# A change to a kernel

A Trainium2 kernel in raw Bass. Each change is traced through the code before it is run; then its result is given, and at the end why.

## The inputs

From the reference program:

~~~python
kernel_name = 'mk_cond_seq_d4_seqx_r4_8f9353'
~~~

The reference program's inputs, by name, type and shape:

~~~text
x: float32 [8, 512, 256]
cond_2048: float32 [8, 512]
itok_S_0_1023: int32 [512]
mask_BxSx1_fk1: float32 [8, 512, 1]
mask_BxS_ff1: float32 [8, 512]
L0_cond_ln_w: float32 [256]
L0_cond_ln_b: float32 [256]
L0_cond_Wq: float32 [256, 256]
L0_cond_bq: float32 [256]
L0_cond_Wk: float32 [256, 256]
L0_cond_bk: float32 [256]
L0_cond_Wv: float32 [256, 256]
L0_cond_bv: float32 [256]
L0_cond_W_emb: float32 [512, 512]
L0_cond_b_emb: float32 [512]
L0_cond_ln2_w: float32 [256]
L0_cond_ln2_b: float32 [256]
L0_cond_W_out: float32 [256, 256]
L0_cond_b_out: float32 [256]
L1_cond_ln_g: float32 [256]
L1_cond_ln_b: float32 [256]
L1_cond_ada_w: float32 [768, 512]
L1_cond_ada_b: float32 [768]
L1_cond_in_proj_w: float32 [1024, 256]
L1_cond_conv_w: float32 [512, 4]
L1_cond_conv_b: float32 [512]
L1_cond_x_proj_w: float32 [96, 512]
L1_cond_dt_proj_w: float32 [512, 64]
L1_cond_dt_proj_b: float32 [512]
L1_cond_A_log: float32 [512, 16]
L1_cond_D_param: float32 [512]
L1_cond_out_proj_w: float32 [256, 512]
L2_cond_norm_w: float32 [256]
L2_cond_norm_b: float32 [256]
L2_cond_q_w: float32 [256, 256]
L2_cond_q_b: float32 [256]
L2_cond_k_w: float32 [256, 256]
L2_cond_k_b: float32 [256]
L2_cond_v_w: float32 [256, 256]
L2_cond_v_b: float32 [256]
L2_cond_emb_w: float32 [512, 512]
L2_cond_emb_b: float32 [512]
L2_cond_sb_norm_w: float32 [256]
L2_cond_sb_norm_b: float32 [256]
L2_cond_out_w: float32 [256, 256]
L2_cond_out_b: float32 [256]
L3_cond_W_ada: float32 [512, 768]
L3_cond_b_ada: float32 [768]
L3_cond_gamma: float32 [256]
L3_cond_beta: float32 [256]
L3_cond_W_in: float32 [256, 1024]
L3_cond_conv_w: float32 [512, 1, 4]
L3_cond_conv_b: float32 [512]
L3_cond_W_xp: float32 [512, 96]
L3_cond_W_dt: float32 [64, 512]
L3_cond_b_dt: float32 [512]
L3_cond_A_log: float32 [512, 16]
L3_cond_D_param: float32 [512]
L3_cond_W_out: float32 [512, 256]
~~~

## The kernel

This version passes the check below. Parts that the changes do not touch are left out, as marked.

~~~python
from contextlib import ExitStack
import numpy as np
import concourse.bass as bass
from concourse import mybir
F32 = mybir.dt.float32
I32 = mybir.dt.int32
BF16 = mybir.dt.bfloat16
ALU = mybir.AluOpType
ACT = mybir.ActivationFunctionType
AX = mybir.AxisListType
P = 128
B, T, D = 8, 512, 256
TB = T // P
DH = D // P
TE = 512
KE = TE // P
H0 = 8
W0 = D // H0
H2 = 16
W2 = D // H2
DI = 512
JB = DI // P
N = 16
R = 64
XD = R + 2 * N
# ... lines 26 to 31 stand in the diff
    [("L0_ln_w", DH), ("L0_ln_b", DH), ("L0_ln2_w", DH), ("L0_ln2_b", DH), ("L0_scale_b", DH), ("L0_shift_b", DH),
     ("L2_ln_w", DH), ("L2_ln_b", DH), ("L2_ln2_w", DH), ("L2_ln2_b", DH), ("L2_scale_b", DH), ("L2_shift_b", DH),
     ("L2_q_bias", DH), ("L2_k_bias", DH)]
    + [(f"L{l}_{n}", c) for l in (1, 3) for n, c in (
        ("ln_w", DH), ("ln_b", DH), ("shift_b", DH), ("scale_b", DH), ("conv_b", JB), ("dt_b", JB),
        ("D", JB), ("conv_w", JB * TAPS), ("A_log", JB * N))]
):
    VEC_LAYOUT[_name] = (_at, _n)
    _at += _n
NVEC = _at
ROWS = ["L0_bq", "L0_bk", "L0_bv", "L0_b_out", "L2_bv", "L2_b_out", "L1_gate_b", "L3_gate_b"]
COND_AT = {"L0": 0, "L2": 2 * D, "L1": 4 * D, "L3": 7 * D}
COND_W = 10 * D
STYLE = ("L0", "L1", "L2", "L3")
def vec(tile, name):
    a, n = VEC_LAYOUT[name]
    return tile[:, a:a + n]
class Chain:
    def __init__(self, eng, sem, per, b):
        self.eng, self.sem, self.per, self.base, self.n = eng, sem, per, b * per, 0
    def link(self, ins):
        ins.then_inc(self.sem, 1)
        self.n += 1
        self.eng.wait_ge(self.sem, self.base + self.n)
    def end(self):
        assert self.n == self.per, (self.n, self.per)
class Semaphores:
    def __init__(self, nc, ctx):
        self.nc, self.ctx, self.all = nc, ctx, []
    def __call__(self, name):
        self.all.append(self.ctx.enter_context(self.nc.semaphore(name)))
        return self.all[-1]
    def clear(self, name):
        with self.nc.Block(name) as block:
            @block.sync
            def _(sp):
                for s in self.all:
                    sp.sem_clear(s)
def linear_attention(nc, io, keep):
    with ExitStack() as ctx:
        sb = lambda name, shape: ctx.enter_context(nc.sbuf_tensor("l0_" + name, shape, F32))
        sems = Semaphores(nc, ctx)
        sem = lambda name: sems("l0_" + name)
        pb = lambda name: ctx.enter_context(nc.psum_tensor("l0_" + name, [P, 2, T], F32))
        vecs, ident, ones, eps, coef = (keep[k] for k in ("vecs", "ident", "ones", "eps", "coef"))
        hb = lambda name, shape: ctx.enter_context(nc.sbuf_tensor("l0_" + name, shape, BF16))
        row_stack, ones_b, k_left, k_right = hb("row_stack", [3, 4 * D]), hb("ones_b", [6, P]), hb("k_left", [6, D]), hb("k_right", [6, B, T])
        rows, row_rest, row_parts = sb("rows", [4, D]), sb("row_rest", [4, D]), hb("row_parts", [4, 3, D])
        mask_rest, mask_parts = sb("mask_rest", [B, T]), hb("mask_parts", [B, 3, T])
        cond_t, silu_c, cond_w = sb("cond_t", [P, KE, B]), sb("silu_c", [P, KE, B]), sb("cond_w", [P, KE, COND_W])
        cond_rows = sb("cond_rows", [B, 4, 2 * D])
        gate_b, one_b, gates = sb("gate_b", [1, 2 * D]), sb("one_b", [1, B]), sb("gates", [B, 2, D])
        raw, bias2 = sb("raw", [P, 4, 2 * DH, B]), sb("bias2", [P, 4, 2 * DH, B])
        w = sb("w", [P, DH, 4 * D])
        wq, wk, wv, wo = (w[:, :, i * D:(i + 1) * D] for i in range(4))
        mask_t = sb("mask_t", [P, B, TB])
        heads = sb("heads", [P, P])
        x_in = sb("x_in", [P, 2, TB, D])
        xn = sb("xn", [P, TB, D])
        xnT = sb("xnT", [P, DH, T])
        stats, moments, rstd = sb("stats", [P, TB, 6]), sb("moments", [P, TB, 2]), sb("rstd", [P, TB])
        stats2, moments2, rstd2 = sb("stats2", [P, TB, 6]), sb("moments2", [P, TB, 2]), sb("rstd2", [P, TB])
        q = sb("q", [P, TB * D])
        q_max, q_sum = sb("q_max", [P, TB * H0]), sb("q_sum", [P, TB * H0])
        k_exp = sb("k_exp", [P, DH, T])
        k_max, k_sum = sb("k_max", [P, DH]), sb("k_sum", [P, DH])
        k_tok = sb("k_tok", [P, TB, D])
        v = sb("v", [P, TB, D])
        qT = sb("qT", [P, DH, T])
        att = sb("att", [P, DH, P])
        yn = sb("yn", [P, TB, D])
        hT = sb("hT", [P, DH, T])
        res = sb("res", [P, 2, TB, D])
        ps_t, ps_q, ps_k, ps_v = pb("ps_t"), pb("ps_q"), pb("ps_k"), pb("ps_v")
# ... lines 106 to 139 left out
        with nc.Block("layer0") as block:
            @block.sync
            def _(sp):
                sp.dma_start(rows[:], io["rows"][:, 0:4 * D].rearrange("o (r d) -> (o r) d", d=D)).then_inc(rows_in, 16)
                sp.dma_start(x_in[:, 0, :, :], io["x"][0:T, :].rearrange("(k p) d -> p k d", p=P)).then_inc(x_ld[0], 16)
                sp.dma_start(vecs[:], io["vecs"]).then_inc(vecs_in, 16)
# ... lines 146 to 204 left out
            def _(dve):
# ... lines 206 to 225 left out
                def coefs(chain, name):
                    l = STYLE.index(name)
                    two = "2" if name in ("L0", "L2") else ""
                    bias, sbias = vec(vecs, name + "_scale_b"), vec(vecs, name + "_shift_b")
                    w, bb = vec(vecs, f"{name}_ln{two}_w"), vec(vecs, f"{name}_ln{two}_b")
                    v = turned_bank(name).rearrange("p (q b) -> p q b", b=B)
                    for h in range(DH):
                        last = dve.tensor_scalar(raw[:, l, h, :], v[:, h, :], bias[:, h:h + 1], 1.0, ALU.add, ALU.add)
                    chain.link(last)
                    for h in range(DH):
                        dve.tensor_scalar(raw[:, l, DH + h, :], v[:, DH + h, :], sbias[:, h:h + 1], None, ALU.add)
# ... lines 237 to 239 left out
                    for h in range(DH):
                        last = dve.tensor_tensor(coef[:, l, 1, h, :], bias2[:, l, h, :], raw[:, l, DH + h, :], ALU.add)
# ... lines 242 to 272 left out
                def result(b, p):
                    dve.wait_ge(o_mm, b + 1)
                    dve.wait_ge(res_free, b + 1)
                    dve.tensor_tensor(res[:, p, :, :].rearrange("p k d -> p (k d)"), ps_v[:].rearrange("p a c -> p (a c)"),
                                      x_in[:, p, :, :].rearrange("p k d -> p (k d)"), ALU.add).then_inc(res_ok, 1)
                def body(b, p, has_prev, has_next, loads):
# ... lines 279 to 295 left out
                    dve.tensor_reduce(q_sum[:], q3, AX.X, ALU.add).then_inc(qsum_ok, 1)
# ... lines 297 to 327 left out
            def _(act):
# ... lines 329 to 335 left out
                def ln_rstd(b, mom, mom_ok, out, step, ok):
# ... lines 337 to 339 left out
                    act.activation(out[:], out[:], ACT.Exp, scale=-0.5).then_inc(ok, 1)
                def silu(b):
                    act.wait_ge(yn_tr, b + 1)
                    for h in range(DH):
                        last = act.activation(hT[:, h, :], ps_t[:, h, :], ACT.Silu, scale=coef[:, 0, 0, h, bass.ds(b, 1)],
# ... lines 345 to 347 left out
                def body(b, p, has_prev, has_next):
# ... lines 349 to 351 left out
                    for h in range(DH):
                        last = act.activation(xnT[:, h, :], ps_t[:, h, :], ACT.Identity, scale=vec(vecs, "L0_ln_w")[:, h:h + 1],
                                              bias=vec(vecs, "L0_ln_b")[:, h:h + 1])
# ... lines 355 to 360 left out
                    act.activation(q[:], q[:], ACT.Exp).then_inc(q_exp, 1)
# ... lines 362 to 364 left out
                    for h in range(DH):
                        last = act.activation(k_exp[:, h, :], ps_k[:, h, :], ACT.Exp, bias=k_max[:, h:h + 1], accum_out=k_sum[:, h:h + 1])
# ... lines 367 to 374 left out
                    for t in range(TB):
                        last = act.activation(v[:, t, :], vv[:, t, :], ACT.Copy, scale=mask_t[:, bass.ds(b, 1), t])
# ... lines 377 to 392 left out
            def _(pe):
# ... lines 394 to 420 left out
                def project(bank, src, weight, bias):
                    for a in range(2):
                        pe.matmul(bank[:, a, :].rearrange("p (i d) -> p i d", d=D), ones_b[0:3, :], bias, start=True, stop=False, skip_group_check=True)
                        for i in range(2):
                            t = 2 * a + i
                            for k in range(DH):
                                last = pe.matmul(bank[:, a, i * D:(i + 1) * D], src[:, k, t * P:(t + 1) * P], weight[:, k, :], start=False,
# ... lines 428 to 517 left out
def mamba(nc, io, keep, layer, src, dst, gathered):
    pre = f"l{layer}_"
    L = f"L{layer}"
    li = STYLE.index(L)
    with ExitStack() as ctx:
# ... lines 523 to 525 left out
        vecs, ident, eps, coef = (keep[k] for k in ("vecs", "ident", "eps", "coef"))
# ... lines 527 to 533 left out
        work = sb("work", [P, JB, T])
# ... lines 535 to 537 left out
        dt_in = conv_in[:, :, TAPS - 1:]
# ... lines 539 to 564 left out
        dt_mm, dti_ok, ln_ok, dt_ok, du_ok, duT_tr, duT_ok = (
            sem("dt_mm"), sem("dti"), sem("ln"), sem("dt"), sem("du"), sem("duT_tr"), sem("duT"))
# ... lines 567 to 572 left out
        gate_ld, prep_v, ln_step, dt_exp, a_ok, dtr_ok, shift_ok, diag_ok, st_ok = (
            sem("gate_ld"), sem("prep_v"), sem("ln_step"), sem("dt_exp"), sem("a_ok"), sem("dtr"), sem("shift"), sem("diag_d"), sem("st"))
# ... lines 575 to 581 left out
        def bank(b, use, i=0):
            if not first(b):
                return misc[:]
            if use in ("x", "dt", "du"):
                return ps_y[:, i, :]
            if use == "xn":
                return ps_dbu[:, i, :]
            if use == "z":
                return (ps_dbu[:, 2, :], misc[:], ps_dbu[:, 0, :], ps_dbu[:, 1, :])[i]
            return ps_dbu[:, 2, :] if use == "xd" else misc[:]
# ... lines 592 to 600 left out
        with nc.Block(f"layer{layer}") as block:
            @block.sync
            def _(sp):
# ... lines 604 to 641 left out
                            y_store(b - 1, 1 - p, tp)
                    if has_prep:
                        sp.wait_ge(c_st, b * 16 + 32)
                        c_load(b + 1, 1 - p, 0)
                    if has_post:
                        out(b - 1)
                    if has_prep:
                        c_load(b + 1, 1 - p, 1)
                    gate_load(b, p)
                def y_store(b, p, tp):
                    sp.wait_ge(og_ok, b * OUT_PARTS + tp + 1)
                    sp.dma_start(y_dram[p][tp * 2 * P:(tp + 1) * 2 * P, :].rearrange("(k p) d -> p k d", p=P), og[:, tp, :, :]).then_inc(y_st, 16)
                sp.sem_inc(stored, 16)
                sp.sem_inc(y_st, 16)
                load_x(0)
                for tile, name in ((w_in, "w_in"), (w_x, "w_x"), (w_dt, "w_dt"), (w_out, "w_out")):
                    sp.dma_start(tile[:], io[f"{L}_{name}"]).then_inc(w_ld, 16)
                load_x(1)
                c_out(0, 0)
                sp.wait_ge(c_st, 16)
                c_load(0, 0, 0)
                c_load(0, 0, 1)
                batches(sp, body)
                res_load(B - 1)
                if gathered:
                    for tp in range(OUT_PARTS):
                        y_store(B - 1, (B - 1) % 2, tp)
                out(B - 1)
                sp.wait_ge(stored, 16 * B + 16)
            @block.scalar
            def _(act):
                act.preload_act_table_set(EXP_LN)
                act.activation(a_neg[:], vec(vecs, L + "_A_log"), ACT.Exp).then_inc(a_exp_ok, 1)
                act.wait_ge(a_ok, 1)
                def ln_rstd(b):
                    act.wait_ge(mom_ok, b + 1)
                    act.activation(rstd[:], moments[:, :, 1], ACT.Ln, bias=eps[:]).then_inc(ln_step, 1)
                    act.wait_ge(ln_step, b * 2 + 1)
                    act.activation(rstd[:], rstd[:], ACT.Exp, scale=-0.5).then_inc(ln_step, 1)
                    act.wait_ge(ln_step, b * 2 + 2)
                    act.activation(neg_rstd[:], rstd[:], ACT.Copy, scale=-1.0).then_inc(rstd_ok, 1)
                def ln_apply(b, part):
                    if part == 0:
                        act.wait_ge(shift_ok, b + 1)
                    for t in (2 * part, 2 * part + 1):
                        last = act.activation(x_in[:, t, :], x_in[:, t, :], ACT.Identity, scale=rstd[:, t:t + 1], bias=shift[:, t:t + 1])
                    if part:
                        last.then_inc(xn_ok, 1)
                def mod(b, half):
                    act.wait_ge(xn_tr, b * DH + half + 1)
                    act.activation(modT[:, half, :], bank(b, "xn", half), ACT.Identity, scale=coef[:, li, 0, half, bass.ds(b, 1)],
                                   bias=coef[:, li, 1, half, bass.ds(b, 1)]).then_inc(mod_ok, 1)
                def x_part(b, j):
                    act.wait_ge(in_mm, b * JB + j + 1)
                    act.activation(conv_in[:, j, TAPS - 1:], bank(b, "x", j), ACT.Copy).then_inc(xc_ok, 1)
                def z_part(b, p, t):
                    act.wait_ge(z_mm, b * TB + t + 1)
                    if t == 0:
                        if not early(b):
                            act.wait_ge(y_ok, b * JB - JB)
                    act.activation(z[:, p, t, :], bank(b, "z", t), ACT.Copy).then_inc(z_ok, 1)
                def silu_u(b):
                    act.wait_ge(conv_ok, b * JB + JB)
                    if not first(b):
                        act.wait_ge(sum_ok, b * UNITS - UNITS + JB + H_RING)
                    act.activation(u[:], work[:], ACT.Silu).then_inc(u_ok, 1)
                def silu_z(b, p):
                    act.wait_ge(z_ok, b * TB + TB)
                    act.activation(z[:, p, :, :], z[:, p, :, :], ACT.Silu).then_inc(zs_ok, 1)
                def turned(b, j):
                    act.wait_ge(y_tr, b * JB + j + 1)
                    act.activation(y[:, j, :], misc[:], ACT.Copy).then_inc(yd_ok, 1)
                def xd(b, p):
                    act.wait_ge(xd_mm, b + 1)
# ... lines 716 to 727 stand in the diff
                def du_tok(b, p, t):
                    act.wait_ge(duT_tr, b * TB + t + 1)
                    act.activation(duT[:, p, t, :], bank(b, "du", t), ACT.Copy).then_inc(duT_ok, 1)
# ... lines 731 to 737 stand in the diff
                        if s in (13, 14, 15, 16): z_part(b, p, s - 13)
                    elif s in (45, 47, 49, 51): z_part(b, p, (s - 45) // 2)
                    if s in (57, 59, 61, 63): du_tok(b, p, (s - 57) // 2)
                def far_step(s, b):
                    if s == 31: ln_rstd(b)
                    if s in (36, 37): ln_apply(b, s - 36)
                    if s in (53, 55): mod(b, (s - 53) // 2)
                def scale_rows(p, n, t):
                    return act.activation(dub[:, n % 2, t, :], duT[:, p, t, :], ACT.Copy, scale=b_tok[:, p, t, n:n + 1])
                def first_rows(b, p, t):
                    act.wait_ge(duT_ok, b * TB + t + 1)
                    if t == 0:
                        act.wait_ge(b_ok, b + 1)
                        if not first(b):
                            act.wait_ge(dbu_ok, b * UNITS - JB + CREDIT)
                    last = scale_rows(p, 0, t)
                    if t == TB - 1:
                        last.then_inc(dub_ok, 1)
                def body(b, p, has_post, has_prep, has_far):
                    act.wait_ge(dt_ok, b * JB + JB)
                    for s in range(UNITS):
                        n, j = s // JB, s % JB
                        act.wait_ge(scan_ok, b * UNITS + s + 1 - DA_RING + CREDIT)
                        act.activation(dA[:, s % DA_RING, :], dt[:, p, j, :], ACT.Exp, scale=a_neg[:, j * N + n:j * N + n + 1]).then_inc(da_ok, 1)
                        if n + 1 < N:
                            if j == 0:
                                act.wait_ge(dbu_ok, b * UNITS + n * JB + CREDIT)
                            last = scale_rows(p, n + 1, j)
                            if j == TB - 1:
                                last.then_inc(dub_ok, 1)
                        if has_post and s in (14, 16, 18, 20): turned(b - 1, (s - 14) // 2)
                        if s == 28:
                            if has_prep:
                                silu_u(b + 1)
                            silu_z(b, p)
                            act.preload_act_table_set(EXP_LN)
                        if has_far: far_step(s, b + 2)
                        if has_prep:
                            prep_step(s, b + 1, 1 - p)
                            if n + 1 == N: first_rows(b + 1, 1 - p, j)
                def opening():
                    ln_rstd(0)
                    for part in range(2):
                        ln_apply(0, part)
                    for half in range(DH):
                        mod(0, half)
                    for s in range(UNITS):
                        if s == 28:
                            silu_u(0)
                            act.preload_act_table_set(EXP_LN)
                        far_step(s, 1)
                        prep_step(s, 0, 0)
                    for t in range(TB):
                        first_rows(0, 0, t)
                opening()
                batches(act, body)
                for j in range(JB):
                    turned(B - 1, j)
            @block.vector
            def _(dve):
                dve.memset(conv_in[:, :, 0:TAPS - 1], 0.0).then_inc(pad_ok, 1)
                dve.sem_inc(scan_ok, CREDIT)
                dve.wait_ge(pad_ok, 1)
                dve.wait_ge(a_exp_ok, 1)
                dve.tensor_scalar(a_neg[:], a_neg[:], -1.0, None, ALU.mult).then_inc(a_ok, 1)
                for j in range(JB):
                    last = dve.tensor_scalar(diag_d[:, j, :], ident[:], vec(vecs, L + "_D")[:, j:j + 1], None, ALU.mult)
                last.then_inc(diag_ok, 1)
                def ln_stats(b, part):
                    if part == 0:
                        dve.wait_ge(x_ld, (b + 1) * 16 * x_loads)
                    for t in (2 * part, 2 * part + 1):
                        last = dve.bn_stats(stats[:, t, :], x_in[:, t, :])
                    if part:
                        last.then_inc(st_ok, 1)
                def ln_moments(b):
                    dve.wait_ge(st_ok, b + 1)
                    dve.sem_inc(passed_v, 1)
                    for t in range(TB):
                        last = dve.bn_aggr(moments[:, t, :], stats[:, t, :])
                    last.then_inc(mom_ok, 1)
                def tap(b, j, k):
                    wcol = VEC_LAYOUT[L + "_conv_w"][0] + j * TAPS
                    if k == 0:
                        dve.wait_ge(xc_ok, b * JB + j + 1)
                        if j == 0 and not first(b):
                            dve.wait_ge(dt_ok, b * JB)
                        dve.tensor_scalar(work[:, j, :], conv_in[:, j, 0:T], vecs[:, wcol:wcol + 1],
                                          vec(vecs, L + "_conv_b")[:, j:j + 1], ALU.mult, ALU.add).then_inc(prep_v, 1)
                    else:
                        dve.wait_ge(prep_v, b * PREP_V + j * (TAPS - 1) + k)
                        dve.scalar_tensor_tensor(work[:, j, :], conv_in[:, j, k:k + T], vecs[:, wcol + k:wcol + k + 1], work[:, j, :],
                                                 ALU.mult, ALU.add).then_inc(prep_v if k < TAPS - 1 else conv_ok, 1)
# ... lines 831 to 842 stand in the diff
                        dve.wait_ge(out_mm, b * OUT_PARTS + 1)
                        dve.wait_ge(zs_ok, b + 1)
                    dve.tensor_tensor(y[:, j, :].rearrange("p (t c) -> p t c", c=P), ps_y[:, j, :].rearrange("p (t c) -> p t c", c=P),
                                      z[:, p, :, j * P:(j + 1) * P], ALU.mult).then_inc(y_ok, 1)
                def out_gate(b, p, tp):
                    dve.wait_ge(out_mm, b * OUT_PARTS + tp + 2)
                    dve.wait_ge(res_ok, b * res_steps + CREDIT)
                    if tp == 0:
                        dve.wait_ge(gate_ld, b * 16 + 16)
                    dve.tensor_tensor(og[:, tp, :, :], misc[:].rearrange("p (k d) -> p k d", d=D),
                                      gate[:, p:p + 1, :].to_broadcast([P, 2, D]), ALU.mult).then_inc(og_ok, 1)
# ... lines 854 to 860 stand in the diff
                    if s == 27: ln_moments(b)
                def post_step(s, b, p):
                    if s in (24, 28): out_gate(b, p, (s - 24) // 4)
                def body(b, p, has_post, has_prep, has_far):
                    for s in range(UNITS):
                        if has_post:
                            post_step(s, b - 1, 1 - p)
                        dve.wait_ge(da_ok, b * UNITS + s + 1)
                        dve.wait_ge(dbu_ok, b * UNITS + s + 1 + CREDIT)
                        dve.wait_ge(sum_ok, b * UNITS + s + 1)
                        dve.tensor_tensor_scan(h[:, h_slot(s), :], dA[:, s % DA_RING, :], ps_dbu[:, dbu_slot(s), :],
                                               0.0, ALU.mult, ALU.add).then_inc(scan_ok, 1)
                        if has_post and s in (5, 6, 7, 8): y_gate(b - 1, 1 - p, s - 5)
                        if has_far:
                            far_step(s, b + 2)
                        if has_prep:
                            prep_step(s, b + 1, 1 - p)
                for part in range(2):
                    ln_stats(0, part)
                ln_moments(0)
                for s in range(UNITS):
                    far_step(s, 1)
                    prep_step(s, 0, 0)
                dve.wait_ge(w_ld, 16 * 4)
                batches(dve, body)
                for j in range(JB):
                    y_gate(B - 1, (B - 1) % 2, j)
                for s in range(UNITS):
                    post_step(s, B - 1, (B - 1) % 2)
            @block.gpsimd
            def _(pool):
                pool.sem_inc(hc_ok, CREDIT)
                pool.sem_inc(res_ok, CREDIT)
                if gathered:
                    pool.wait_ge(idx_ld, 32)
                def next_rows(b):
                    pool.wait_ge(xn_tr, b * DH)
                    pool.sem_inc(passed_p, 1)
                    pool.tensor_scalar(idx_x[:], idx_x[:], float(T), None, ALU.add).then_inc(idx_ok, 1)
                def gather_x(b, t):
                    if t == 0 and not first(b):
                        pool.wait_ge(idx_ok, b)
                        pool.sem_inc(passed_p, 1)
                    pool.indirect_dma_start(x_in[:, t, :], None, src[:, :], bass.IndirectOffsetOnAxis(ap=idx_x[:, t:t + 1], axis=0)).then_inc(x_ld, 16)
                def dt_u(b, p, j):
                    pool.wait_ge(dt_ok, b * JB + j + 1)
                    pool.tensor_tensor(dt_in[:, j, :], dt[:, p, j, :], u[:, j, :], ALU.mult).then_inc(du_ok, 1)
                def ln_shift(b):
                    pool.wait_ge(rstd_ok, b + 1)
                    pool.tensor_tensor(shift[:], moments[:, :, 0], neg_rstd[:], ALU.mult).then_inc(shift_ok, 1)
                def residual(b, tp):
                    pool.wait_ge(og_ok, b * OUT_PARTS + tp + 1)
                    if tp == 0:
                        pool.wait_ge(res_ld, b * 16 + 16)
                    pool.tensor_tensor(res[:, 2 * tp:2 * tp + 2, :], res[:, 2 * tp:2 * tp + 2, :], og[:, tp, :, :], ALU.add).then_inc(res_ok, 1)
                def gather_y(b, p, t):
                    if t == 0:
                        pool.wait_ge(y_st, b * OUT_PARTS * 16 + OUT_PARTS * 16 + 16)
                        pool.wait_ge(res_ok, b * OUT_PARTS + CREDIT)
                        pool.sem_inc(passed_p, 1)
                    pool.indirect_dma_start(y_rows[:, t, :], None, y_dram[p], bass.IndirectOffsetOnAxis(ap=idx[:, t:t + 1], axis=0)).then_inc(yr_ld, 16)
                def residual_rows(b, tp):
                    pool.wait_ge(yr_ld, (b * TB + TB) * 16)
                    if tp == 0:
                        pool.wait_ge(res_ld, b * 16 + 16)
                    pool.tensor_tensor(res[:, 2 * tp:2 * tp + 2, :], res[:, 2 * tp:2 * tp + 2, :], y_rows[:, 2 * tp:2 * tp + 2, :], ALU.add).then_inc(res_ok, 1)
                def body(b, p, has_post, has_prep, has_far):
                    for s in range(UNITS):
                        if gathered and has_far:
                            if s == 4: next_rows(b + 2)
                            if s in (6, 8, 10, 12): gather_x(b + 2, (s - 6) // 2)
                        if gathered and has_post:
                            if s in (40, 41, 42, 43): gather_y(b - 1, 1 - p, s - 40)
                            if s in (53, 58): residual_rows(b - 1, (s - 53) // 5)
                        if has_post:
                            if not gathered and s in (34, 37): residual(b - 1, (s - 34) // 3)
                        if has_far and s == 32: ln_shift(b + 2)
                        n, j = s // JB, s % JB
                        if s % (C_GROUP * JB) == 0:
                            g = n // C_GROUP
                            pool.wait_ge(c_ld[g % 2], b * 32 + (g // 2) * 16 + 16)
                        pool.wait_ge(scan_ok, b * UNITS + s + 1 + CREDIT)
                        pool.tensor_tensor(h[:, h_slot(s), :], h[:, h_slot(s), :], c_all[:, (n // C_GROUP) % 2, n % C_GROUP, :], ALU.mult).then_inc(hc_ok, 1)
                        if has_prep and s in (43, 45, 47, 49): dt_u(b + 1, 1 - p, (s - 43) // 2)
                if gathered:
                    for t in range(TB):
                        gather_x(0, t)
                ln_shift(0)
                if gathered:
                    next_rows(1)
                    for t in range(TB):
                        gather_x(1, t)
                ln_shift(1)
                for j in range(JB):
                    dt_u(0, 0, j)
                batches(pool, body)
                if gathered:
                    for t in range(TB):
                        gather_y(B - 1, (B - 1) % 2, t)
                    for tp in range(OUT_PARTS):
                        residual_rows(B - 1, tp)
                else:
                    for tp in range(OUT_PARTS):
                        residual(B - 1, tp)
            @block.tensor
            def _(pe):
                pe.sem_inc(dbu_ok, CREDIT)
                pe.sem_inc(sum_ok, H_RING)
                pe.sem_inc(out_mm, 1)
                def xn_half(b, half):
                    pe.wait_ge(xn_ok, b + 1)
                    if first(b):
                        pass
                    elif half:
                        pe.wait_ge(mod_ok, b * DH + 1)
                    else:
                        pe.wait_ge(z_ok, b * TB)
                        pe.wait_ge(b_ok, b)
                    for t in range(TB):
                        last = pe.transpose(bank(b, "xn", half)[:, t * P:(t + 1) * P], x_in[:, t, half * P:(half + 1) * P], ident[:])
                    last.then_inc(xn_tr, 1)
                def in_proj(b, e):
                    if e == 0:
                        pe.wait_ge(mod_ok, b * DH + DH)
                    elif not first(b):
                        pe.wait_ge(xc_ok, b * JB + e)
                    for k in range(DH):
                        last = pe.matmul(bank(b, "x", e), w_in[:, k, e * P:(e + 1) * P], modT[:, k, :], start=(k == 0), stop=(k == DH - 1))
                    last.then_inc(in_mm, 1)
                def z_proj(b, t):
# ... lines 991 to 997 stand in the diff
                        last = pe.matmul(bank(b, "z", t), modT[:, k, t * P:(t + 1) * P], w_in[:, k, DI:2 * DI], start=(k == 0), stop=(k == DH - 1))
                    last.then_inc(z_mm, 1)
                def y_turn(b, j, x_too):
                    pe.wait_ge(y_ok, b * JB + j + 1)
                    if j:
                        pe.wait_ge(yd_ok, b * JB + j)
                    elif x_too:
                        pe.wait_ge(xc_ok, (b + 2) * JB + JB)
                    elif isinstance(b, int) and b == B - 1:
                        pe.wait_ge(og_ok, b * OUT_PARTS)
                    else:
                        pe.wait_ge(duT_ok, (b + 1) * TB + TB)
                    for t in range(TB):
                        last = pe.transpose(misc[:, t * P:(t + 1) * P], y[:, j, t * P:(t + 1) * P], ident[:])
                    last.then_inc(y_tr, 1)
                def x_proj(b, half, after_post):
                    if half == 0:
                        pe.wait_ge(u_ok, b + 1)
                        if first(b):
                            pe.wait_ge(z_ok, 1)
                        if after_post:
                            pe.wait_ge(og_ok, b * OUT_PARTS - OUT_PARTS)
                        else:
                            pe.wait_ge(xc_ok, b * JB + JB)
                    for k in (2 * half, 2 * half + 1):
                        last = pe.matmul(bank(b, "xd")[0:XD, :], w_x[:, k, :], u[:, k, :], start=(k == 0), stop=(k == JB - 1), skip_group_check=True)
                    if half:
                        last.then_inc(xd_mm, 1)
                def b_turn(b, p):
                    pe.wait_ge(xd_ok, b + 1)
                    for t in range(TB):
                        last = pe.transpose(misc[:, t * XD:(t + 1) * XD], x_dbl[:, p, t * P:(t + 1) * P], ident[0:XD, 0:XD])
                    last.then_inc(b_tr, 1)
                def dt_proj(b, p, j):
                    if first(b):
                        pass
# ... lines 1034 to 1040 stand in the diff
                    if first(b):
                        pass
                    elif t:
                        pe.wait_ge(duT_ok, b * TB + t)
                    elif before_far:
                        pe.wait_ge(mod_ok, (b + 1) * DH + DH)
                    else:
                        pe.wait_ge(z_ok, b * TB + TB)
                    for j in range(JB):
                        last = pe.transpose(bank(b, "du", t)[:, j * P:(j + 1) * P], dt_in[:, j, t * P:(t + 1) * P], ident[:])
                    last.then_inc(duT_tr, 1)
                def out_proj(b, t):
                    tp, i = t // 2, t % 2
                    if i:
                        pass
                    elif tp:
                        pe.wait_ge(og_ok, b * OUT_PARTS + tp)
                    else:
                        pe.wait_ge(yd_ok, b * JB + JB)
                    for k in range(JB):
                        last = pe.matmul(misc[:, i * D:(i + 1) * D], y[:, k, t * P:(t + 1) * P], w_out[:, k, :], start=(k == 0), stop=(k == JB - 1),
                                         skip_group_check=True)
                    if i:
                        last.then_inc(out_mm, 1)
                def prep_step(s, b, p, after_post, before_far):
                    if s in (1, 4, 7, 10): in_proj(b, (s - 1) // 3)
                    if first(b):
                        if s in (11, 12, 13, 14): z_proj(b, s - 11)
                    elif s in (44, 46, 48, 50): z_proj(b, (s - 44) // 2)
                    if s in (30, 31): x_proj(b, s - 30, after_post)
                    if s == 34: b_turn(b, p)
                    if s in (36, 38, 40, 42): dt_proj(b, p, (s - 36) // 2)
                    if s in (56, 58, 60, 62): du_turn(b, (s - 56) // 2, before_far)
                def far_step(s, b):
                    if s in (52, 54): xn_half(b, (s - 52) // 2)
                def skip_term(b, j):
                    if not first(b):
                        pe.wait_ge(y_ok, b * JB - JB + j + 1)
                    elif j == 0:
                        pe.wait_ge(diag_ok, 1)
                    for t in range(TB):
                        pe.matmul(ps_y[:, j, t * P:(t + 1) * P], u[:, j, t * P:(t + 1) * P], diag_d[:, j, :], start=(t == 0), stop=False,
                                  skip_group_check=True)
                def sum_states(b, s):
                    n, j = s // JB, s % JB
                    if n == 0:
                        skip_term(b, j)
                    pe.wait_ge(hc_ok, b * UNITS + s + 1 + CREDIT)
                    for t in range(TB):
                        last = pe.matmul(ps_y[:, j, t * P:(t + 1) * P], h[:, h_slot(s), t * P:(t + 1) * P], ident[:], is_transpose=True,
                                         start=False, stop=(n == N - 1), skip_group_check=True)
                    last.then_inc(sum_ok, 1)
                def body(b, p, has_post, has_prep, has_far):
                    for s in range(UNITS):
                        n, j = s // JB, s % JB
                        if s >= SUM_LAG:
                            sum_states(b, s - SUM_LAG)
                        elif has_post:
                            sum_states(b - 1, UNITS - SUM_LAG + s)
                        if j == 0:
                            pe.wait_ge(dub_ok, b * N + n + 1)
                        pe.wait_ge(scan_ok, b * UNITS + s + 1 - dbu_back(s) + CREDIT)
                        for t in range(TB):
                            last = pe.transpose(ps_dbu[:, dbu_slot(s), t * P:(t + 1) * P], dub[:, n % 2, t, j * P:(j + 1) * P], ident[:])
                        last.then_inc(dbu_ok, 1)
                        if has_post and s in (13, 15, 17, 19):
                            y_turn(b - 1, (s - 13) // 2, has_prep)
                        if has_post and s in (21, 22, 25, 26):
                            out_proj(b - 1, (21, 22, 25, 26).index(s))
                        if has_far:
                            far_step(s, b + 2)
                        if has_prep:
                            prep_step(s, b + 1, 1 - p, has_post, has_far)
                for half in range(DH):
                    xn_half(0, half)
# ... lines 1116 to 1140 left out
def softmax_attention(nc, io, keep):
    with ExitStack() as ctx:
# ... lines 1143 to 1145 left out
        vecs, ident, ones, eps, coef = (keep[k] for k in ("vecs", "ident", "ones", "eps", "coef"))
# ... lines 1147 to 1209 left out
        with nc.Block("layer2") as block:
# ... lines 1211 to 1326 left out
            def _(dve):
# ... lines 1328 to 1348 left out
                def split(b, i, g):
                    n = b * 2 * DH + i * DH + g + 1
                    bias = vec(vecs, "L2_q_bias" if i == 0 else "L2_k_bias")[:, g:g + 1]
# ... lines 1352 to 1354 left out
                    dve.scalar_tensor_tensor(rest[:, g, :], halves[g][:], bias, parts[:, i, 0, g, :], ALU.add, ALU.subtract).then_inc(rest_ok, 1)
# ... lines 1356 to 1402 left out
                def result(b, t):
                    dve.wait_ge(o_mm, b * OUT + t + 1)
                    dve.wait_ge(res_ld, b * 16 + 16)
                    dve.tensor_tensor(res[:, 2 * t:2 * t + 2, :], halves[t][:].rearrange("p (k d) -> p k d", d=D), res[:, 2 * t:2 * t + 2, :], ALU.add).then_inc(res_ok, 1)
# ... lines 1407 to 1486 left out
            def _(act):
                act.preload_act_table_set(EXP_LN)
                act.sem_inc(exp_ok, RING)
                def ln_rstd(b, mom, mom_sem, out, step, ok):
# ... lines 1491 to 1493 left out
                    act.activation(out[:], out[:], ACT.Exp, scale=-0.5).then_inc(ok, 1)
                def xnT_half(b, h):
                    act.wait_ge(xn_tr, b * DH + h + 1)
                    act.activation(xnT[:, h, :], halves[h][:], ACT.Identity, scale=vec(vecs, "L2_ln_w")[:, h:h + 1],
                                   bias=vec(vecs, "L2_ln_b")[:, h:h + 1]).then_inc(xnT_ok, 1)
                def first_part(b, i, g):
# ... lines 1500 to 1502 left out
                    act.activation(parts[:, i, 0, g, :], halves[g][:], ACT.Identity, bias=vec(vecs, "L2_q_bias" if i == 0 else "L2_k_bias")[:, g:g + 1]).then_inc(p1_ok, 1)
                def v_part(b, p, h):
# ... lines 1505 to 1507 left out
                    for t in (2 * h, 2 * h + 1):
                        last = act.activation(v[:, p, t, :, 0:W2], halves[h][:, (t % 2) * D:(t % 2 + 1) * D].rearrange("p (h c) -> p h c", c=W2), ACT.Copy,
                                              scale=mask_t[:, bass.ds(b, 1), t])
                    last.then_inc(v_ok, 1)
                def silu_half(b, h):
                    act.wait_ge(yn_tr, b * DH + h + 1)
                    act.activation(hT[:, h, :], halves[h][:], ACT.Silu, scale=coef[:, 2, 0, h, bass.ds(b, 1)],
# ... lines 1515 to 1524 left out
                def run(b, p, has_post, has_next, has_after):
                    n = 0
                    for i in range(2 * HALF_USES):
                        pair, t = i // TB, i % TB
                        for half in range(2):
# ... lines 1530 to 1532 left out
                            act.activation(probs[:, pair % GH, half, t, :], ring[:, n % RING, :], ACT.Exp).then_inc(exp_ok, 1)
# ... lines 1534 to 1569 left out
            def _(pe):
                reader = {}
                def take(bank, ok, value):
                    if bank.name in reader:
                        pe.wait_ge(*reader[bank.name])
                    reader[bank.name] = (ok, value)
# ... lines 1576 to 1592 left out
                def tokens(bank, src, weight, bias, t):
                    if t % 2 == 0:
                        pe.matmul(bank[:].rearrange("p (i d) -> p i d", d=D), ones_b[:], bias_pair(bias), start=True, stop=False, skip_group_check=True)
                    for k in range(DH):
                        last = pe.matmul(bank[:, (t % 2) * D:(t % 2 + 1) * D], src[:, k, t * P:(t + 1) * P], weight[:, k, :], start=False,
# ... lines 1598 to 1728 left out
def build(nc, io):
    with ExitStack() as ctx:
        sb = lambda name, shape: ctx.enter_context(nc.sbuf_tensor(name, shape, F32))
        keep = {
            "vecs": sb("vecs", [P, NVEC]),
# ... lines 1734 to 1748 left out
def _layout(i):
    f = {k: np.asarray(v) for k, v in i.items()}
    vecs = np.zeros((P, NVEC), np.float32)
    def put(name, a):
        c, n = VEC_LAYOUT[name]
        vecs[:, c:c + n] = a
# ... lines 1755 to 1764 left out
    for l, (g, bb, ab, db) in m.items():
        c = f"L{l}_cond_"
        put(f"L{l}_ln_w", _halves(f[c + g], DH))
        put(f"L{l}_ln_b", _halves(f[c + bb], DH))
        put(f"L{l}_shift_b", _halves(f[c + ab][:D], DH))
        put(f"L{l}_scale_b", _halves(f[c + ab][D:2 * D], DH))
        put(f"L{l}_conv_b", _halves(f[c + "conv_b"], JB))
        put(f"L{l}_dt_b", _halves(f[c + db], JB))
        put(f"L{l}_D", _halves(f[c + "D_param"], JB))
        put(f"L{l}_conv_w", _blocks(f[c + "conv_w"].reshape(DI, TAPS)).reshape(P, JB * TAPS))
        put(f"L{l}_A_log", _blocks(f[c + "A_log"]).reshape(P, JB * N))
# ... lines 1776 to 1778 left out
    out = {
# ... lines 1780 to 1782 left out
        "vecs": vecs,
# ... lines 1784 to 1817 left out
~~~

## The check

Each version is built for the chip and then run in the instruction-level simulator with its race detector on. The run must end, and the outputs must be finite and agree with the reference within bounds. A version can fail by a data race, a semaphore race, a deadlock, NaN or inf, wrong values, a read of memory that it has not written, or a refusal by the build. The simulator fills memory that was never written with NaN and refuses most reads of bytes that still belong to an earlier tile.

## Change 1, to the kernel above

~~~diff
--- before.py
+++ after.py
@@ -26,6 +26,7 @@
 TAPS = 4
 EPS = 1e-5
 MASKED = 1000000.0
+SOFT_TOP = 20.0
 VEC_LAYOUT = {}
 _at = 0
 for _name, _n in (
@@ -716,12 +717,9 @@
                     if not early(b):
                         act.wait_ge(c_st, b * 16 - 16)
                     act.activation(x_dbl[:, p, :], bank(b, "xd")[0:XD, :], ACT.Copy).then_inc(xd_ok, 1)
-                def softplus_abs(b, j):
-                    act.wait_ge(dtr_ok, b * JB + j + 1)
-                    act.activation(work[:, j, :], dt_in[:, j, :], ACT.Abs).then_inc(dti_ok, 1)
                 def softplus_exp(b, j):
                     act.wait_ge(dti_ok, b * JB + j + 1)
-                    act.activation(work[:, j, :], work[:, j, :], ACT.Exp, scale=-1.0).then_inc(dt_exp, 1)
+                    act.activation(work[:, j, :], work[:, j, :], ACT.Exp).then_inc(dt_exp, 1)
                 def softplus_log(b, j):
                     act.wait_ge(dt_exp, b * JB + j + 1)
                     act.activation(work[:, j, :], work[:, j, :], ACT.Ln, bias=1.0).then_inc(ln_ok, 1)
@@ -731,7 +729,6 @@
                 def prep_step(s, b, p):
                     if s in (3, 6, 9, 12): x_part(b, (s - 3) // 3)
                     if s == 33: xd(b, p)
-                    if s in (40, 42, 44, 46): softplus_abs(b, (s - 40) // 2)
                     if s in (41, 43, 45, 47): softplus_exp(b, (s - 41) // 2)
                     if s in (42, 44, 46, 48): softplus_log(b, (s - 42) // 2)
                     if first(b):
@@ -831,12 +828,14 @@
                 def b_copy(b, p):
                     dve.wait_ge(b_tr, b + 1)
                     dve.tensor_copy(b_tok[:, p, :, :], misc[:, 0:TB * XD].rearrange("p (t c) -> p t c", c=XD)[:, :, R:R + N]).then_inc(b_ok, 1)
+                def dt_low(b, j):
+                    dve.tensor_scalar(work[:, j, :], bank(b, "dt", j), vec(vecs, L + "_dt_b")[:, j:j + 1], SOFT_TOP, ALU.add, ALU.min).then_inc(dti_ok, 1)
                 def dt_raw(b, j):
                     dve.wait_ge(dt_mm, b * JB + j + 1)
                     dve.tensor_scalar(dt_in[:, j, :], bank(b, "dt", j), vec(vecs, L + "_dt_b")[:, j:j + 1], None, ALU.add).then_inc(dtr_ok, 1)
                 def softplus_sum(b, p, j):
                     dve.wait_ge(ln_ok, b * JB + j + 1)
-                    dve.scalar_tensor_tensor(dt[:, p, j, :], dt_in[:, j, :], 0.0, work[:, j, :], ALU.max, ALU.add).then_inc(dt_ok, 1)
+                    dve.scalar_tensor_tensor(dt[:, p, j, :], dt_in[:, j, :], 0.0, work[:, j, :], ALU.add, ALU.max).then_inc(dt_ok, 1)
                 def y_gate(b, p, j):
                     dve.wait_ge(sum_ok, b * UNITS + UNITS - JB + j + 1 + H_RING)
                     if j == 0:
@@ -854,7 +853,9 @@
                 def prep_step(s, b, p):
                     if 9 <= s < 9 + JB * TAPS: tap(b, (s - 9) // TAPS, (s - 9) % TAPS)
                     if s == 34: b_copy(b, p)
-                    if s in (36, 38, 40, 42): dt_raw(b, (s - 36) // 2)
+                    if s in (36, 38, 40, 42):
+                        dt_raw(b, (s - 36) // 2)
+                        dt_low(b, (s - 36) // 2)
                     if s in (43, 45, 47, 49): softplus_sum(b, p, (s - 43) // 2)
                 def far_step(s, b):
                     if s in (25, 26): ln_stats(b, s - 25)
@@ -991,7 +992,7 @@
                     if first(b):
                         pass
                     elif t == 0:
-                        pe.wait_ge(dtr_ok, b * JB + JB)
+                        pe.wait_ge(dti_ok, b * JB + JB)
                     else:
                         pe.wait_ge(z_ok, b * TB + t)
                     for k in range(DH):
@@ -1034,7 +1035,7 @@
                     elif j == 0:
                         pe.wait_ge(b_ok, b + 1)
                     else:
-                        pe.wait_ge(dtr_ok, b * JB + j)
+                        pe.wait_ge(dti_ok, b * JB + j)
                     pe.matmul(bank(b, "dt", j), w_dt[:, j * P:(j + 1) * P], x_dbl[0:R, p, :], start=True, stop=True).then_inc(dt_mm, 1)
                 def du_turn(b, t, before_far):
                     pe.wait_ge(du_ok, b * JB + JB)
~~~

### Trace

1. The diff by hunk.
   - A constant `SOFT_TOP = 20.0` is added.
   - ACT loses `softplus_abs`, which wrote `work` and incremented `dti_ok`. `softplus_exp` drops `scale=-1.0`.
   - The ACT `prep_step` loses the calls at s 40, 42, 44, 46.
   - DVE gains `dt_low`: it reads `bank(b, "dt", j)` and the `dt_b` column, writes `work[:, j, :]` and increments `dti_ok`. `softplus_sum` swaps its ops to add, then max.
   - The DVE `prep_step` calls `dt_low` after each `dt_raw`, at s 36, 38, 40, 42.
   - PE `z_proj` and `dt_proj` now wait on `dti_ok` where they waited on `dtr_ok`.

2. Arithmetic. With x = dt_mm output + bias, `dt_in` = x and `work` = min(x, 20). Exp gives e^min(x,20), at most 4.85e8, finite in fp32. Ln with bias 1.0 gives log(1 + e^min(x,20)). The sum is max(x + 0.0, that).
   - x = -3: log(1.0498) = 0.0486, and the max picks it. Correct.
   - x = 10: log(1 + 22026) = 10.000045, above 10. Correct.
   - x = 30: log(1 + e^20) = 20.0, and the max gives 30. Correct to fp32.
   
   No infinity arises, because the min comes before Exp. Strongly negative x gives Exp near 0 and Ln(1) = 0, and max(x, 0) = 0; the old form gave the same small value. The values match softplus.

3. Operands. `dve.tensor_scalar(work[:, j, :], bank(...), dt_b column, SOFT_TOP, ALU.add, ALU.min)` has one PSUM tensor input, a [P,1] SBUF scalar and one immediate. The Trainium skill's PSUM page allows a VectorE instruction one tensor input from PSUM, and here there is one. The output is fp32 in SBUF, [128, 512] in both. `coefs` already mixes a column and an immediate. `softplus_sum` keeps its operands and only its ops change. `SOFT_TOP` is a module global defined before use.

4. Does DVE overwrite `work` while ACT `silu_u` still reads it? Before, the first overwrite was ACT's own `softplus_abs`, behind `silu_u` on one queue. Now it is DVE's. Chain for batch b:
   - `silu_u` increments `u_ok` to b+1.
   - PE `x_proj` half 0 does `pe.wait_ge(u_ok, b + 1)`, and half 1 increments `xd_mm`.
   - ACT `xd` waits on `xd_mm` and increments `xd_ok`.
   - PE `b_turn` waits `xd_ok, b + 1`. `dt_proj(b, p, 0)` follows on the PE and increments `dt_mm`.
   - DVE `dt_raw` waits `dt_mm, b * JB + 1`, and `dt_low` sits behind that wait.
   
   This holds for `first(b)` too, where `dt_proj` takes `pass`, because `b_turn` at s 34 precedes s 36 on the PE. For b = 0, `u_ok` must be 1; for b = 7 it must be 8. All four columns of `work` have been read before `dt_low(b, 0)` issues. The `u_ok` wait closes this.

5. Does `dt_low` collide with the taps' writes to `work`? The last tap increments `conv_ok`, and `silu_u` waits `conv_ok, b * JB + JB`; the chain of step 4 begins after it. The s order agrees: taps run s 9 to 24, `dt_low` from 36.

6. ACT reading `work`: `softplus_exp(b, j)` waits `dti_ok, b * JB + j + 1`. DVE increments `dti_ok` once per `dt_low`, four per batch.
   - b = 0, j = 0: wait 1, met by `dt_low(0,0)`.
   - b = 3, j = 2: wait 15, met by the 15th `dt_low`.
   - b = 7, j = 3: wait 32, met by the last.
   
   The old ACT increment is gone, so DVE is the sole incrementer and no other increment can meet a wait. ACT's in-place Ln still waits on `dt_exp`, and DVE's read waits on `ln_ok`.

7. The removed block carried ACT's `wait_ge(dtr_ok, ...)`. What relied on it? `softplus_sum` reads `dt_in[:, j, :]`, written by `dt_raw` on its own engine. The Trainium skill's VectorE page says that order on the queue alone does not make such a read safe. Here the read waits `ln_ok, b * JB + j + 1`, which needs `dt_exp`, then `dti_ok`, incremented by `dt_low(b, j)`, which stands behind `dt_raw(b, j)` in DVE's FIFO. The read is fenced.

8. Can PE overwrite `misc` while either DVE read runs? For b not first, `bank(b, "dt", j)` is `misc[:]` for all j. `dt_proj(b, p, 1)` waits `dti_ok, b * JB + 1`, incremented on completion of `dt_low(b, 0)`, the later read. `dt_raw(b, 0)`, the earlier read, has no PE wait of its own now. The same engine's strict FIFO covers it; the kernel uses that form elsewhere, as in `ln_apply`, where only the last of several instructions increments. At b = 4, j = 3 the PE waits 19, reached by `dt_low(4, 2)`. `z_proj(b, 0)` waits `dti_ok, b * JB + JB`, so at b = 4 it waits 20, after the last `dt_low`. Had these waits stayed on `dtr_ok`, the PE write could have met `dt_low`'s read; the moved waits prevent that bank collision.

9. First batch: bank `ps_y[:, j, :]`. `dt_proj` writes bank j without a wait, while `dt_low` reads bank j-1 or lower: different banks. The next writer of `ps_y` is `du_turn(0, t)`, which waits `du_ok, JB`. The Pool increments that after `dt_ok`, incremented by `softplus_sum(0, j)`, which comes after every `dt_low`: at s 42 `dt_low(0, 3)` precedes `softplus_sum(0, 3)` at 49. `du_ok` = 4 needs `dt_ok` = 4. Ordered.

10. Reuse of `work` and `dt_in` by the next batch. `tap(b+1, 0, 0)` waits `dt_ok, (b+1) * JB`, so each sum has read `work`. For `dt_in`, the Pool's `dt_u` waits `dt_ok, b * JB + j + 1` before writing column j. Then `du_turn` reads it on the PE, and `x_part(b+1)` waits on the PE's later `in_mm`. The change adds no new reader.

11. Deadlock? The cycle to test is PE `dt_proj(j)` to `dti_ok` j to DVE `dt_low(j-1)` to `dt_mm` j to PE `dt_proj(j-1)`, which was issued earlier. `dt_low` has no wait of its own. DVE at s 43 waits `ln_ok` j = 0; ACT reaches Exp at s 41 and Ln at s 42. ACT's scan-paced wait at s 42 needs only `scan_ok` up to s + 1 - `DA_RING` + `CREDIT`. The value of `DA_RING` is in a left-out line, but those waits and s positions are unchanged. ACT lost one wait, which cannot add a cycle.

12. `dtr_ok` keeps its increments with no printed waiter left. Each increment is followed by an awaited `dti_ok` from the same queue, so it is done long before the layer ends. The clearing code of this layer is left out.

13. Weighing. No fault was found. The riskiest new access is DVE's write of `work[:, j, :]` in `dt_low`, which lost ACT's program order behind `silu_u`; `pe.wait_ge(u_ok, b + 1)` in `x_proj`, followed through `xd_ok` and `dt_mm`, closes it. Second is the double read of `misc`, closed by `pe.wait_ge(dti_ok, b * JB + j)`. The forecast is a pass, with small residual risk in the left-out lines.

Verdict before the run: it passes the check (chance of passing: 91 in 100).

### Result

The version passed the check. It also gave the right result on a Trainium2 chip.

## Why change 1 passed

A near version failed with a data race:

~~~text
RaceCondition: Single-core race (core 0)
READ(l1_conv_in) without proper synchronization with prior op WRITE(l1_conv_in) which is DVE instruction #370, but this READ is only synchronized with DVE instructions through #369.
Prior Instruction I-3699 : DVE TensorScalarPtr out=[dt.float32@l1_conv_in_set+3:[[2060, 128], [1, 512]]] in=[dt.float32@l1_ps_y_set:[[2048, 128], [1, 512]], dt.float32@vecs_set+40:[[228, 128], [1, 1]]] op0=AluOpType.add reverse0=False op1=AluOpType.bypass reverse1=False apply_transpose=False is_tensor_scalar_addr=False is_scalar_tensor_tensor=False is_tensor_tensor_scan=False negate_second_output=False  update:S[l1_dtr]++1
[cut]
~~~

From that version to this one:

~~~diff
--- before.py
+++ after.py
@@ -830,7 +830,7 @@
                     dve.tensor_copy(b_tok[:, p, :, :], misc[:, 0:TB * XD].rearrange("p (t c) -> p t c", c=XD)[:, :, R:R + N]).then_inc(b_ok, 1)
                 def dt_low(b, j):
-                    dve.wait_ge(dt_mm, b * JB + j + 1)
                     dve.tensor_scalar(work[:, j, :], bank(b, "dt", j), vec(vecs, L + "_dt_b")[:, j:j + 1], SOFT_TOP, ALU.add, ALU.min).then_inc(dti_ok, 1)
                 def dt_raw(b, j):
+                    dve.wait_ge(dt_mm, b * JB + j + 1)
                     dve.tensor_scalar(dt_in[:, j, :], bank(b, "dt", j), vec(vecs, L + "_dt_b")[:, j:j + 1], None, ALU.add).then_inc(dtr_ok, 1)
                 def softplus_sum(b, p, j):
@@ -855,6 +855,6 @@
                     if s == 34: b_copy(b, p)
                     if s in (36, 38, 40, 42):
+                        dt_raw(b, (s - 36) // 2)
                         dt_low(b, (s - 36) // 2)
-                        dt_raw(b, (s - 36) // 2)
                     if s in (43, 45, 47, 49): softplus_sum(b, p, (s - 43) // 2)
                 def far_step(s, b):
@@ -993,5 +993,5 @@
                         pass
                     elif t == 0:
-                        pe.wait_ge(dtr_ok, b * JB + JB)
+                        pe.wait_ge(dti_ok, b * JB + JB)
                     else:
                         pe.wait_ge(z_ok, b * TB + t)
@@ -1036,5 +1036,5 @@
                         pe.wait_ge(b_ok, b + 1)
                     else:
-                        pe.wait_ge(dtr_ok, b * JB + j)
+                        pe.wait_ge(dti_ok, b * JB + j)
                     pe.matmul(bank(b, "dt", j), w_dt[:, j * P:(j + 1) * P], x_dbl[0:R, p, :], start=True, stop=True).then_inc(dt_mm, 1)
                 def du_turn(b, t, before_far):
~~~

The easiest thing to break was the fence on `softplus_sum`'s read of `dt_in[:, j, :]`. The removed `softplus_abs` carried it: ACT waited `dtr_ok` before it incremented `dti_ok`, so `ln_ok` implied that `dt_raw` had finished.

Now the chain is `dti_ok`, `dt_exp`, `ln_ok`, and it starts at `dt_low`. It covers `dt_raw(b, j)` only because `dt_raw(b, ...)` is called before `dt_low(b, ...)` in the DVE `prep_step`.

The near version called them the other way round. Its message names DVE #370, which writes `l1_conv_in_set+3` (`dt_in`, column 0) from `l1_ps_y` and updates `l1_dtr`: `dt_raw(0, 0)`. The read was ordered only through #369, which is `dt_low(0, 0)`. The reader is not named; likely it is `softplus_sum(0, 0, 0)`, since `ln_ok` at 1 proves only `dti_ok` at 1.

The rule comes from the message and the VectorE page: a DVE read after a DVE write needs a wait or an explicit drain, and a wait covers the incrementing DVE compute instruction and the compute before it on that queue. The wait on `dt_mm` moved with the order: it stands in `dt_raw`, so both PSUM reads stay behind it.

The early overwrite of `work` is held by `pe.wait_ge(u_ok, b + 1)`, which leads to `dt_mm`.

The trace in hindsight. The forecast was right. Step 7 decided it: it named the read of `dt_in` by `softplus_sum` and closed it because `dti_ok` is incremented by `dt_low(b, j)`, "which stands behind `dt_raw(b, j)`". The near version breaks exactly that order. The recounts agree: waits of 15 and 32 in step 6, 19 and 20 in step 8, e^20 about 4.85e8 in step 2. Steps 11 and 12 left `DA_RING` and this layer's clearing code open; the pass shows no hang or semaphore race from them in the simulator, and the chip gave the right result.

To carry over. When a removed block on another engine carried the wait that fenced one same-engine read, check that the instruction now incrementing the semaphore stands after every write which that read needs. With two producers and one awaited increment, their order decides it.
